# A change to a kernel

A Trainium2 kernel in raw Bass. Each change is traced through the code before it is run; then its result is given, and at the end why.

## The inputs

The reference program's inputs, by name, type and shape:

~~~text
x: float32 [6250, 128]
src: int32 [106250]
dst: int32 [106250]
edge_attr_128: float32 [106250, 128]
L0_gnn_phm_rule: float32 [4, 4, 4]
L0_gnn_W: float32 [4, 32, 32]
L0_gnn_bias: float32 [128]
L0_gnn_beta: float32 []
L1_gnn_W: float32 [128, 128]
L1_gnn_a: float32 [64]
~~~

## The kernel

This version passes the check below. Parts that the changes do not touch are left out, as marked.

~~~python
import concourse.bass as bass
from concourse import mybir
from contextlib import ExitStack
F32 = mybir.dt.float32
BF16 = mybir.dt.bfloat16
I32 = mybir.dt.int32
# ... lines 7 to 13 stand in the diff
                stage(s - lag, (s - lag) % unroll, (s - lag) // unroll)
    turns = (count - 1) // unroll
    first = -(-(max(lag for lag, _ in stages) + reach) // unroll)
    for s in range(first * unroll):
        static_step(s)
    with eng.Fori(first, turns) as i:
# ... lines 20 to 26 stand in the diff
        for lag, stage in stages:
            if 0 <= s - lag < count:
                stage(s - lag)
def apart(eng):
    eng.nop(nofuse=True)
def later(item, n):
    return not isinstance(item, int) or item >= n
def gnn_kernel(nc, x_in, src_in, dst_in, ea_in, rule_in, w0_in, bias_in, beta_in, w1_in, a_in, out):
    N, D = x_in.shape
    E = src_in.shape[0]
    PH = rule_in.shape[0]
    DB = D // PH
    HD = a_in.shape[0] // 2
    H = D // HD
    GB = 4
    GE = GB * P
    RING = 8
    NG = -(-E // (GE * RING)) * RING
# ... lines 45 to 47 left out
    NT = -(-N // P)
    LAST = N - (NT - 1) * P
    NBAT = -(-NT // GB)
    TW = D + 2 * H
    IN_BANK = 3
# ... lines 53 to 55 left out
    WIN = GE
# ... lines 57 to 60 left out
    WGT = 4
    HRING = 4
    assert NT % GB == 1 and (NBAT - 1) % WXB == 0 and WGT == WXB and NG % RING == 0
    ctx = ExitStack()
    with ctx:
        def sb(name, shape, dt=F32):
            return ctx.enter_context(nc.sbuf_tensor(name, shape, dt))
        def sem(name):
            return ctx.enter_context(nc.semaphore(name))
        def sems(name, n):
            return [sem(f"{name}{i}") for i in range(n)]
# ... lines 72 to 75 left out
        ident = sb("ident", [P, P])
# ... lines 77 to 82 left out
        head_pick = sb("head_pick", [P, H])
# ... lines 84 to 104 left out
        nodes = sb("nodes", [P, NT, D])
        hn = sb("hn", [P, 2, GB, D])
        hn_row = hn[:, :, :, :].rearrange("p u t d -> p u (t d)")
        hT = sb("hT", [P, 2, GE])
        stats = sb("stats", [P, NT, 6])
        mean_2 = sb("mean_2", [P, NT])
        spread_v = sb("spread_v", [P, NT])
        newton = sb("newton", [P, NT])
        norm = sb("norm", [P, 2, NT])
# ... lines 114 to 121 stand in the diff
        def over(buffer):
            flat = buffer[:, :, :] if len(buffer.shape) == 3 else buffer[:, :, :, :].rearrange("p a b c -> p a (b c)")
            return flat.rearrange("p a b -> p (a b)")[:, 0:CT * P].rearrange("p (t e) -> p t e", e=P)
        acc = sb("acc", [P, 2, N + WIN])
        msg = sb("msg", [P, RING, GB, TW])
        meta_g = sb("meta_g", [P, RING, 2 * GB], I32)
        flags = sb("flags", [P, 2, HALF * GE + 1], BF16)
        window = sb("window", [P, RING, GB, H])
# ... lines 130 to 132 left out
        drop = sb("drop", [P, RING])
        scale = sb("scale", [P, RING])
        carried = sb("carried", [P, 2])
        wgt = sb("wgt", [P, WGT, GB, D])
        prod = sb("prod", [P, 2, GB, D])
        onehot = sb("onehot", [P, RING, GB, P])
# ... lines 139 to 144 stand in the diff
        dst_i, prev_i, src_i = (over(b).bitcast(I32) for b in (pos, elu_e, fin))
        dst_f, src_f, start_f = (over(b) for b in (aggT, hT, seg_max))
        sums = ctx.enter_context(nc.psum_tensor("sums", [P, 2, 2, WIN], F32))
        row_psum = sums[:, 1, 0, :]
# ... lines 149 to 155 stand in the diff
        self_pool = sem("self_pool")
        pads_in = sem("pads_in")
        edges_in = sem("edges_in")
        weights_in = sem("weights_in")
        x_loaded = sems("x_loaded", LDX)
# ... lines 161 to 180 left out
        ln0_h = sems("ln0_h", WXB)
        ln0_part = sem("ln0_part")
        ln0_sum = sems("ln0_sum", WXB)
        h_stored = sems("h_stored", WXB)
# ... lines 185 to 190 left out
        mid_agg = sem("mid_agg")
        mid_out = sem("mid_out")
        mid_h = sem("mid_h")
        mid_hT_psum = sem("mid_hT_psum")
        mid_hT = sem("mid_hT")
        mid_wx_psum = sem("mid_wx_psum")
# ... lines 197 to 212 stand in the diff
                flagged=sems(f"flagged{k}_", 2),
                loaded=sems(f"loaded{k}_", (RING, 0)[k]),
                windowed=sems(f"windowed{k}_", (0, RING)[k]),
                gathered=sems(f"gathered{k}_", (HRING, RING)[k]),
# ... lines 217 to 224 left out
                weighed=sem(f"weighed{k}"),
                onehots=sem(f"onehots{k}"),
                onehotsT=sem(f"onehotsT{k}"),
                spread=sem(f"spread{k}"),
                targets=sem(f"targets{k}"),
                logits=sem(f"logits{k}"),
                multiplied=sem(f"multiplied{k}"),
                summed=sem(f"summed{k}"),
                merged=sem(f"merged{k}"),
                factored=sem(f"factored{k}"),
                acts=sem(f"acts{k}"),
            )
        L0, L1 = layer_sems(0), layer_sems(1)
        NE_DMA = 9
# ... lines 239 to 246 stand in the diff
            parts = (word % OFF, word // OFF % OFF, word // (OFF * OFF))
            return [0] + [nc.s_assert_within(eng.snap(x), 0, WIN - P, skip_runtime_bounds_check_because=
                                             "9 bits each, made by a min with WIN - P") for x in parts]
        @block.sync
        def _(sp):
# ... lines 252 to 254 left out
            for k in range(LDX - 1):
                sp.dma_start(nodes[:, k * step:(k + 1) * step, :],
# ... lines 257 to 259 left out
            sp.dma_start(nodes[0:LAST, NT - 1, :], x_in[(NT - 1) * P:N, :]).then_inc(x_loaded[LDX - 1], 16)
# ... lines 261 to 277 left out
            sp.dma_start(bias_all[:, :], bias_in.rearrange("(a d) -> a d", a=1).to_broadcast([P, D])).then_inc(weights_in, 16)
            sp.dma_start(beta[:, :], beta_in.rearrange("(a d) -> a d", a=1).to_broadcast([P, 1])).then_inc(weights_in, 16)
# ... lines 280 to 302 left out
            def store_h(b, u, use):
                sp.wait_ge(ln0_h[u], use + 1)
                if isinstance(b, int) and b == NBAT - 1:
                    sp.dma_start(h_dram[b * GE:N, :], wgt[0:LAST, u, 0, :]).then_inc(h_stored[u], 16)
                else:
                    sp.dma_start(h_dram[bass.ds(b * GE, GE), :].rearrange("(t p) d -> p t d", p=P),
                                 wgt[:, u, :, :]).then_inc(h_stored[u], 16)
            sweep(sp, NBAT, WXB, [(0, store_h)])
            def load_lists(g, s, use, k):
                half = slice(s, s + HALF)
                if later(g, RING):
                    sp.wait_ge(k["onehots"], g - (RING - HALF))
# ... lines 315 to 323 left out
                sp.dma_start(meta_g[:, half, :], meta[:, bass.ds(g, HALF), :]).then_inc(k["listed"][s // HALF], 16)
            def load_flags(g, s, k, rows):
                if later(g, RING):
                    sp.wait_ge(k["dropped"], g - (RING - HALF))
# ... lines 328 to 331 left out
            def load0(g, s, use):
                if s % HALF == 0:
                    load_lists(g, s, use, L0)
                if later(g, RING):
                    sp.wait_ge(L0["multiplied"], g - (RING - 1))
# ... lines 337 to 355 left out
            def store_wx(b, u, use):
                sp.wait_ge(mid_wx, b + 1)
                if isinstance(b, int) and b == NBAT - 1:
                    sp.dma_start(wx_dram[b * GE:N, :], msg[0:LAST, u, 0, :]).then_inc(wx_stored[u], 16)
# ... lines 360 to 362 left out
            sweep(sp, NBAT, WXB, [(0, store_wx)])
            sp.wait_ge(packed_ready, 1)
            def load1(g, s, use):
                if s % HALF == 0:
                    load_lists(g, s, use, L1)
                if isinstance(g, int) and g == 0:
                    for u in range(WXB):
                        sp.wait_ge(wx_stored[u], 16 * ((NBAT - 1 - u) // WXB + 1))
                if later(g, RING):
                    sp.wait_ge(L1["targets"], g - (RING - 1))
                first = sp.value_load(blk_row[0:1, 1, bass.ds(g * GB, 1)], min_val=0, max_val=N - 1)
                offset = offsets(sp, g)
                for b in range(GB):
                    sp.dma_start(window[:, s, b, :], wx_dram[bass.ds(first + offset[b], P), D + H:TW]).then_inc(L1["windowed"][s], 16)
            def flags1(g, s, use):
# ... lines 378 to 393 stand in the diff
            left = max(E - g * GE, 0)
            return (left >= P) + (left % P > 0)
        @block.gpsimd
        def _(pool):
# ... lines 398 to 400 left out
            pool.memset(ident[:, :], 0.0).then_inc(self_pool, 1)
# ... lines 402 to 404 left out
            pool.memset(head_pick[:, :], 0.0).then_inc(self_pool, 1)
            pool.wait_ge(self_pool, 5)
            pool.affine_select(out=ident[:, :], in_=ident[:, :], pattern=[[-1, P]], compare_op=ALU.not_equal,
# ... lines 408 to 416 left out
            pool.affine_select(out=head_spread[:, :], in_=head_spread[:, :], pattern=[[1, D]], compare_op=ALU.is_ge,
                               fill=0.0, base=0, channel_multiplier=-HD).then_inc(self_pool, 1)
            pool.wait_ge(self_pool, 10)
            pool.affine_select(out=head_mask[:, :], in_=head_mask[:, :], pattern=[[HD, H]], compare_op=ALU.is_ge,
                               fill=0.0, base=HD - 1, channel_multiplier=-1).then_inc(self_pool, 1)
            pool.affine_select(out=head_spread[:, :], in_=head_spread[:, :], pattern=[[-1, D]], compare_op=ALU.is_ge,
                               fill=0.0, base=HD - 1, channel_multiplier=HD).then_inc(self_pool, 1)
# ... lines 424 to 431 left out
            def batch_numbers(b, u, done):
                n = 1 if isinstance(b, int) and b == NBAT - 1 else GB
                apart(pool)
                pool.tensor_copy(norm_b[:, u, :, 0:n], norm[:, :, bass.ds(b * GB, n)]).then_inc(done, 1)
# ... lines 436 to 439 left out
            def residual(b, u, use):
                if u not in DVE_SLOTS:
                    pool.wait_ge(ln0_h[u], use + 1)
                    apart(pool)
                    last = isinstance(b, int) and b == NBAT - 1
                    t = GB if not last else 1
                    tiles = nodes[:, bass.ds(b * GB, t), :] if not last else nodes[:, b * GB:b * GB + 1, :]
                    pool.tensor_tensor(tiles, tiles, wgt[:, u, 0:t, :], ALU.add).then_inc(ln0_sum[u], 1)
# ... lines 448 to 451 left out
            def gather0(g, s, use):
                pool.wait_ge(L0["listed"][s // HALF], 16 * (use + 1))
                if later(g, HRING):
                    pool.wait_ge(L0["lifted"], g - (HRING - 1))
                apart(pool)
                for b in range(GB):
                    pool.indirect_dma_start(hg[:, s % HRING, b, :], None, h_dram,
                                            bass.IndirectOffsetOnAxis(ap=meta_g[:, s, b:b + 1], axis=0)
                                            ).then_inc(L0["gathered"][s % HRING], 16)
            sweep_edges(pool, [(0, gather0)])
            def polish0(b):
                w = LAST if b == NBAT - 1 else GE
# ... lines 464 to 466 left out
                pool.tensor_tensor(diff[:, b % 2, 0:w], acc[:, 1, b * GE:b * GE + w], ring_h[:, b % HRING, 0:w], ALU.mult
                                   ).then_inc(mid_near, 1)
            straight(NBAT, [(0, polish0)])
            def gather1(g, s, use):
                pool.wait_ge(L1["listed"][s // HALF], 16 * (use + 1))
                if later(g, RING):
                    pool.wait_ge(L1["multiplied"], g - (RING - 1))
                apart(pool)
                for b in range(GB):
                    pool.indirect_dma_start(msg[:, s, b, :], None, wx_dram,
                                            bass.IndirectOffsetOnAxis(ap=meta_g[:, s, b:b + 1], axis=0)
                                            ).then_inc(L1["gathered"][s], 16)
# ... lines 479 to 492 stand in the diff
                if u not in DVE_SLOTS:
                    act.wait_ge(ln0_numbers, b + 1)
# ... lines 495 to 497 left out
                    apart(act)
                    for t in range(1 if isinstance(b, int) and b == NBAT - 1 else GB):
                        ins = act.activation(wgt[:, u, t, :], nodes[:, bass.ds(b * GB + t, 1), :].rearrange("p a d -> p (a d)"),
                                             ACT.Relu, bias=norm_b[:, u, 1, t:t + 1], scale=norm_b[:, u, 0, t:t + 1])
                    ins.then_inc(ln0_h[u], 1)
            act.wait_ge(const_ready, 1)
            meta_t = meta[:, :, :].rearrange("p (t g) k -> p t g k", t=CT)
            for t in range(CT):
                act.wait_ge(table_T, 2 * t + 1)
                act.activation(meta_t[:, t, :, 0:GB], bank[2][:, 0:P].rearrange("p (g b) -> p g b", b=GB), ACT.Copy
                               ).then_inc(table_out, 1)
                act.wait_ge(table_T, 2 * t + 2)
# ... lines 510 to 524 stand in the diff
                apart(act)
                act.activation(carried[:, :], acc[:, :, bass.ds(node, 1)].rearrange("p k a -> p (k a)"), ACT.Copy,
# ... lines 527 to 537 stand in the diff
            for u in range(WXB):
                if u not in DVE_SLOTS:
                    act.wait_ge(ln0_sum[u], (NBAT - 1 - u) // WXB + 1)
            def weigh0(g, s, use):
                act.wait_ge(L0["unturned"], g + 1)
                if later(g, WGT):
                    act.wait_ge(L0["summed"], g - (WGT - 1))
                act.activation(wgt[:, s % WGT, :, :], bank[2][:, :].rearrange("p (b d) -> p b d", b=GB), ACT.Exp)
                if later(g, 1):
                    act.wait_ge(L0["multiplied"], g)
                act.activation(wgt_psum, bank[2][:, :], ACT.Exp).then_inc(L0["weighed"], 1)
                act.wait_ge(L0["dropped"], g + 1)
                act.activation(scale[:, s:s + 1], drop[:, s:s + 1], ACT.Exp).then_inc(L0["factored"], 1)
            def merge0(g, s, use):
                merge(g, s, use, L0, None)
            def lift0(g, s, use):
                turn = 2 * use + (s >= HRING)
                act.wait_ge(L0["gathered"][s % HRING], 64 * (turn + 1))
                if later(g, 1):
                    act.wait_ge(L0["added"], g)
                act.activation(row_psum, ring_h[:, s % HRING, :], ACT.Copy).then_inc(L0["lifted"], 1)
            sweep_edges(act, [(5, merge0), (0, lift0), (3, weigh0)])
            act.wait_ge(L0["merged"], NG)
            def seed0(b):
                w = LAST if b == NBAT - 1 else GE
                if b >= HRING:
                    act.wait_ge(mid_out, b - HRING + 1)
                near = ring_h[:, b % HRING, 0:w]
                act.activation(near, acc[:, 1, b * GE:b * GE + w], ACT.Ln).then_inc(mid_log, 1)
                act.wait_ge(mid_log, b + 1)
                act.activation(bank[b % HRING][:, 0:w], near, ACT.Exp, scale=-1.0)
                act.activation(near, near, ACT.Exp, scale=-1.0).then_inc(mid_seed, 1)
            straight(NBAT, [(0, seed0)])
            act.wait_ge(normed, 2)
            def h1(b):
                if b >= 2:
                    act.wait_ge(mid_hT_psum, b - 1)
                for t in range(1 if b == NBAT - 1 else GB):
                    n = b * GB + t
                    ins = act.activation(hn[:, b % 2, t, :], nodes[:, n, :], ACT.Relu,
                                         bias=norm[:, 1, n:n + 1], scale=norm[:, 0, n:n + 1])
                ins.then_inc(mid_h, 1)
            straight(NBAT, [(0, h1)])
            def weigh1(g, s, use):
# ... lines 582 to 584 left out
                act.activation(head_wgt, logit_d[:, s % 2, :], ACT.Exp).then_inc(L1["headed"], 1)
                if later(g, WGT):
                    act.wait_ge(L1["summed"], g - (WGT - 1))
                act.activation(wgt[:, s % WGT, :, :].rearrange("p b (h d) -> p (b h) d", h=H),
                               logit_d[:, s % 2, :].rearrange("p (k a) -> p k a", a=1).to_broadcast([P, GB * H, HD]),
                               ACT.Exp).then_inc(L1["weighed"], 1)
                act.activation(scale[:, s:s + 1], bank[3][:, 64 + s:65 + s], ACT.Exp).then_inc(L1["factored"], 1)
            def spread1(g, s, use):
                act.wait_ge(L1["onehotsT"], g + 1)
# ... lines 594 to 619 stand in the diff
            links = [0]
            def link(ins):
                links[0] += 1
                ins.then_inc(setup_dve, 1)
                dve.wait_ge(setup_dve, links[0])
            def statistics(b):
                apart(dve)
                for t in range(1 if isinstance(b, int) and b == NBAT - 1 else GB):
                    ins = dve.bn_stats(stats[:, bass.ds(b * GB + t, 1), :].rearrange("p a k -> p (a k)"),
                                       nodes[:, bass.ds(b * GB + t, 1), :].rearrange("p a d -> p (a d)"))
                ins.then_inc(measured, 1)
            def norm_all_nodes():
# ... lines 632 to 634 left out
                link(dve.tensor_tensor(v, stats[:, :, 2], stats[:, :, 5], ALU.add))
# ... lines 636 to 675 left out
            def h0(b, u, use):
                if u in DVE_SLOTS:
# ... lines 678 to 684 left out
                    for t in range(GB):
                        ins = dve.tensor_scalar(run_max[:, 0, t * D:(t + 1) * D],
                                                nodes[:, bass.ds(b * GB + t, 1), :].rearrange("p a d -> p (a d)"),
                                                norm_b[:, u, 0, t:t + 1], norm_b[:, u, 1, t:t + 1], ALU.mult, ALU.add)
                    ins.then_inc(ln0_part, 1)
                    dve.wait_ge(ln0_part, 3 * made + 1)
                    lnx = run_max[:, 0, :].rearrange("p (t d) -> p t d", d=D)
                    dve.tensor_scalar(wgt[:, u, :, :], lnx, 0.0, None, ALU.max).then_inc(ln0_h[u], 1)
                    tiles = nodes[:, bass.ds(b * GB, GB), :]
                    dve.scalar_tensor_tensor(tiles, lnx, 0.0, tiles, ALU.max, ALU.add).then_inc(ln0_part, 2)
# ... lines 695 to 709 left out
            dve.tensor_scalar(beta_ident[:, :], ident[:, :], beta[:, 0:1], None, ALU.mult).then_inc(beta_ready, 1)
            for j in range(2):
                ins = dve.tensor_scalar(a_heads[:, j * H:(j + 1) * H], head_mask[:, :], a_col[:, j:j + 1], None, ALU.mult)
            ins.then_inc(a_made, 1)
            dve.wait_ge(aug_psum, 1)
            dve.tensor_copy(w1_aug[:, 0:D], bank[0][:, 0:D])
            dve.tensor_copy(w1_aug[:, D:TW], bank[0][:, D:TW]).then_inc(aug_ready, 1)
            def one_hot(g, s, use, k):
                if later(g, RING):
                    dve.wait_ge(k["summed"], g - (RING - 1))
                dve.wait_ge(k["listed"][s // HALF], 16 * (use + 1))
                key = meta_g[:, s, GB:2 * GB].bitcast(F32)
                for b in range(GB):
                    ins = dve.tensor_scalar(onehot[:, s, b, :], iota_f[:, :], key[:, b:b + 1], None, ALU.is_equal)
                ins.then_inc(k["onehots"], 1)
            def segment_max(g, s, use, k, n, data):
                par = s % 2
                run = run_max[0:n, par, :] if k is L0 else head_run
                run_end = run_max[0:n, 1 - par, GE - 1:GE] if k is L0 else seg_max[0:n, 1 - par, GE - 1:GE]
                lo = s % HALF * GE
                flag = flags[0:n, s // HALF, lo:lo + GE + 1]
                dve.wait_ge(k["flagged"][s // HALF], 16 * (use + 1))
                if isinstance(g, int) and g == 0:
                    before = -BIG
                else:
                    dve.wait_ge(k["dropped"], g)
                    before = run_end
                dve.tensor_tensor_scan(run, flag[:, 0:GE], data, before, ALU.add, ALU.max
                                       ).then_inc(k["scanned"], 1)
                dve.wait_ge(k["scanned"], 2 * g + 1)
                dve.tensor_tensor_scan(seg_max[0:n, par, ::-1], flag[:, GE:0:-1], run[:, ::-1], -BIG,
                                       ALU.add, ALU.max).then_inc(k["scanned"], 1)
                dve.wait_ge(k["scanned"], 2 * g + 2)
                if not (isinstance(g, int) and g == 0):
                    if later(g, RING):
                        dve.wait_ge(k["factored"], g - (RING - 1))
                    dve.scalar_tensor_tensor(drop[0:n, s:s + 1], run_end, seg_max[0:n, par, 0:1],
                                             flag[:, 0:1], ALU.subtract, ALU.add).then_inc(k["dropped"], 1)
                else:
                    dve.memset(drop[0:n, s:s + 1], 0.0).then_inc(k["dropped"], 1)
# ... lines 750 to 758 left out
            def maxima0(g, s, use):
                par = s % 2
# ... lines 761 to 766 left out
            def products0(g, s, use):
                if later(g, 2):
                    dve.wait_ge(L0["summed"], g - 1)
                dve.wait_ge(L0["weighed"], g + 1)
                dve.tensor_tensor(prod[:, s % 2, :, :], wgt_psum.rearrange("p (b d) -> p b d", b=GB), msg[:, s, :, 0:D],
                                  ALU.mult).then_inc(L0["multiplied"], 1)
            def one_hot0(g, s, use):
                if later(g, RING):
                    dve.wait_ge(L0["summed"], g - (RING - 1))
# ... lines 776 to 778 left out
                dve.tensor_tensor(onehot[:, s, :, :], steps, key, ALU.is_equal).then_inc(L0["onehots"], 1)
# ... lines 780 to 783 left out
            def part_of_bias(ins):
                parts[0] += 1
                ins.then_inc(bias_step, 1)
# ... lines 787 to 797 left out
            dve.wait_ge(L0["merged"], NG)
            def divide0(b):
# ... lines 800 to 804 left out
                dve.scalar_tensor_tensor(ring_h[:, b % HRING, 0:w], near, -1.0, acc[:, 0, b * GE:b * GE + w],
                                         ALU.mult, ALU.mult).then_inc(mid_agg, 1)
            def finish0(b):
                last = b == NBAT - 1
# ... lines 809 to 811 left out
                tiles = nodes[0:rows, b * GB:b * GB + t, :]
# ... lines 813 to 822 left out
            def hT1(b, u, use):
# ... lines 824 to 827 left out
                dve.tensor_copy(hT[:, u % 2, 0:w], bank[u % 2][:, 0:w]).then_inc(mid_hT, 1)
            def wx1(b, u, use):
# ... lines 830 to 832 left out
                if not (isinstance(b, int) and b == NBAT - 1):
                    dve.tensor_copy(msg[:, u, IN_BANK, :], sums[:, u % 2, 1, 0:TW])
                t = 1 if isinstance(b, int) and b == NBAT - 1 else IN_BANK
                dve.tensor_copy(msg[:, u, 0:t, :], bank[2 + u % 2][:, 0:t * TW].rearrange("p (t d) -> p t d", d=TW)
                                ).then_inc(mid_wx, 1)
            sweep(dve, NBAT, WXB, [(1, hT1), (3, wx1)])
            def one_hot1(g, s, use):
                one_hot(g, s, use, L1)
            def logits1(g, s, use):
                dve.wait_ge(L1["gathered"][s], 64 * (use + 1))
                dve.wait_ge(L1["targets"], g + 1)
# ... lines 844 to 857 stand in the diff
                    dve.wait_ge(L1["weighed"], g - 1)
                dve.tensor_tensor(logit_d[:, s % 2, :], logit[:, s % WGT, :], bank[3][:, 0:GB * H], ALU.subtract
                                  ).then_inc(L1["shifted"], 1)
            def products1(g, s, use):
                if later(g, 2):
                    dve.wait_ge(L1["summed"], g - 1)
                dve.wait_ge(L1["headed"], g + 1)
                head = head_wgt.rearrange("p (b h a) -> p b h a", h=H, a=1).to_broadcast([P, GB, H, HD])
# ... lines 866 to 906 stand in the diff
            pe.wait_ge(dst_rows, 1)
            pe.matmul(bank[0][:, 0:CT], group_pick[:, :], dst_f[:, :, 0], start=True, stop=True).then_inc(base_found, 1)
            pe.wait_ge(src_rows, 1)
            pe.wait_ge(key_rows, 1)
            for t in range(CT):
                if t:
                    pe.wait_ge(table_out, 2 * t - 1)
                pe.transpose(bank[2][:, 0:P], src_f[:, t, :], ident[:, :]).then_inc(table_T, 1)
                if t:
                    pe.wait_ge(table_out, 2 * t)
                pe.transpose(bank[3][:, 0:P], dst_f[:, t, :], ident[:, :]).then_inc(table_T, 1)
            pe.wait_ge(weights_in, 16 * W_DMA)
            pe.wait_ge(a_made, 1)
            pe.transpose(bank[0][:, 0:D], w1[:, :], ident[:, :])
            pe.matmul(bank[0][:, D:TW], w1[:, :], a_heads[:, :], start=True, stop=True).then_inc(aug_psum, 1)
            pe.wait_ge(aug_ready, 1)
            pe.wait_ge(packed_ready, 1)
# ... lines 924 to 940 stand in the diff
                pe.wait_ge(L0["added"], g + 1)
                if later(g, 2):
                    pe.wait_ge(L0["shifted"], g - 1)
                for b in range(GB):
                    ins = pe.matmul(bank[s % 2][:, b * P:(b + 1) * P], msg[:, s, b, 0:D], beta_ident[:, :],
                                    start=True, stop=True)
                ins.then_inc(L0["msgT"], 1)
            def unturn0(g, s, use):
                pe.wait_ge(L0["shifted"], g + 1)
                if later(g, 1):
                    pe.wait_ge(L0["weighed"], g)
                for b in range(GB):
                    ins = pe.transpose(bank[2][:, b * P:(b + 1) * P], diff[:, s % 2, b * P:(b + 1) * P], ident[:, :])
                ins.then_inc(L0["unturned"], 1)
            def sums0(g, s, use):
                segment_sums(g, s, L0)
# ... lines 957 to 960 left out
            def layer_out(b):
                last = b == NBAT - 1
# ... lines 963 to 965 left out
                elif b == 0:
                    pe.wait_ge(L0["merged"], NG)
                pe.matmul(sums[0:rows, b % 2, 0, 0:t * D], ones_parts[:, 0:rows],
                          bias_parts[:, 0:t, :].rearrange("p t d -> p (t d)"), start=True, stop=False, skip_group_check=True)
                pe.wait_ge(mid_agg, b + 1)
                for i in range(t):
                    ins = pe.matmul(sums[0:rows, b % 2, 0, i * D:(i + 1) * D],
                                    ring_h[:, b % HRING, i * P:i * P + rows], phm[:, :, :].rearrange("p j b -> p (j b)"),
                                    start=False, stop=(i == t - 1), skip_group_check=True)
                ins.then_inc(mid_out, 1)
            straight(NBAT, [(0, layer_out)])
            def turn_h(b, u, use):
# ... lines 978 to 980 left out
                for t in range(1 if isinstance(b, int) and b == NBAT - 1 else GB):
                    ins = pe.transpose(bank[u][:, t * P:(t + 1) * P], hn[:, u, t, :], ident[:, :])
                ins.then_inc(mid_hT_psum, 1)
            def layer_in(b, u, use):
# ... lines 985 to 989 left out
                for t in range(1 if isinstance(b, int) and b == NBAT - 1 else GB):
                    where = sums[:, u, 1, 0:TW] if t == IN_BANK else bank[2 + u][:, t * TW:(t + 1) * TW]
                    ins = pe.matmul(where, hT[:, u, t * P:(t + 1) * P], w1_aug[:, :], start=True, stop=True)
                ins.then_inc(mid_wx_psum, 1)
            sweep(pe, NBAT, 2, [(1, turn_h), (2, layer_in)])
            pe.wait_ge(mid_wx, NBAT)
            def onehotT1(g, s, use):
                pe.wait_ge(L1["onehots"], g + 1)
                if later(g, 1):
                    pe.wait_ge(L1["spread"], g)
                for b in range(GB):
                    ins = pe.transpose(bank[0][:, b * P:(b + 1) * P], onehot[:, s, b, :], ident[:, :])
                ins.then_inc(L1["onehotsT"], 1)
            def targets1(g, s, use):
                pe.wait_ge(L1["spread"], g + 1)
                pe.wait_ge(L1["windowed"][s], 16 * GB * (use + 1))
# ... lines 1006 to 1012 stand in the diff
                pe.wait_ge(L1["logits"], 2 * g + 2)
# ... lines 1014 to 1020 stand in the diff
                if later(g, 1):
                    pe.wait_ge(L1["shifted"], g)
                if later(g, 1):
                    pe.wait_ge(L1["factored"], g)
                pe.matmul(bank[3][:, 64 + s:65 + s], head_spread[:, :], drop[0:H, s:s + 1], start=True, stop=True)
# ... lines 1026 to 1047 stand in the diff
    import numpy as _np
    import concourse.bacc as _bacc
    from concourse.bass_utils import run_bass_kernel_spmd as _run
# ... lines 1051 to 1063 left out
~~~

## The check

Each version is built for the chip and then run in the instruction-level simulator with its race detector on. The run must end, and the outputs must be finite and agree with the reference within bounds. A version can fail by a data race, a semaphore race, a deadlock, NaN or inf, wrong values, a read of memory that it has not written, or a refusal by the build. The simulator fills memory that was never written with NaN and refuses most reads of bytes that still belong to an earlier tile.

## Change 1, to the kernel above

~~~diff
--- before.py
+++ after.py
@@ -7,7 +7,7 @@
 ALU = mybir.AluOpType
 ACT = mybir.ActivationFunctionType
 P = 128
-def sweep(eng, count, unroll, stages, reach=2):
+def sweep(eng, count, unroll, stages, reach=2, until=None):
     def static_step(s):
         for lag, stage in stages:
             if 0 <= s - lag < count:
@@ -20,7 +20,7 @@
         for u in range(unroll):
             for lag, stage in stages:
                 stage(i * unroll + (u - lag), (u - lag) % unroll, i if u >= lag else i - 1)
-    for s in range(turns * unroll, count + max(lag for lag, _ in stages)):
+    for s in range(turns * unroll, until or count + max(lag for lag, _ in stages)):
         static_step(s)
 def straight(count, stages):
     for s in range(count + max(lag for lag, _ in stages)):
@@ -114,8 +114,9 @@
         norm_b = sb("norm_b", [P, WXB, 2, GB])
         ring_h = sb("ring_h", [P, HRING, GE])
         hg = ring_h[:, :, :].rearrange("p r (b d) -> p r b d", d=D)
-        inv_head = sb("inv_head", [P, GB * H])
+        inv_head = sb("inv_head", [P, 2, GB * H])
         aggT = ring_h[:, 2:4, :]
+        FIN = 4
         pos = sb("pos", [P, 2, GE])
         elu_e = sb("elu_e", [P, 2, GE])
         fin = sb("fin", [P, 2, GE])
@@ -139,6 +140,8 @@
         onehotT = sb("onehotT", [P, 2, GE])
         bias_hi, bias_mid, bias_lo = (hn[:, 0, i, :].bitcast(BF16)[:, 0:D] for i in range(3))
         bias_rest = hn[:, 1, 0, :]
+        res = onehot[:, 0:FIN, :, :].rearrange("p s b d -> p s (b d)")
+        above = wgt[:, :, :, :].rearrange("p s b d -> p s (b d)")
         logit_v = sb("logit_v", [P, GB * H])
         logit = sb("logit", [P, WGT, GB * H])
         logit_d = sb("logit_d", [P, 2, GB * H])
@@ -149,7 +152,9 @@
         wgt_psum = sums[:, 1, 1, :]
         head_wgt = sums[:, 1, 0, 0:GB * H]
         head_run = sums[0:H, 1, 1, :]
-        bank = [ctx.enter_context(nc.psum_tensor(f"bank{i}", [P, GE], F32)) for i in range(4)]
+        banks = ctx.enter_context(nc.psum_tensor("banks", [P, 4, GE], F32))
+        bank = [banks[:, i, :] for i in range(4)]
+        own_sums, spare_sums = sums[:, 0, :, :], banks[:, 0:2, :]
         iota_psum = bank[3][:, 0:P]
         LDX = 5
         const_ready = sem("const_ready")
@@ -197,16 +202,16 @@
         mid_wx = sem("mid_wx")
         wx_stored = sems("wx_stored", WXB)
         pads_stored = sem("pads_stored")
-        fin_num = sem("fin_num")
-        fin_den = sem("fin_den")
         fin_psum = sem("fin_psum")
         fin_inv = sem("fin_inv")
         fin_y = sem("fin_y")
         fin_neg = sem("fin_neg")
         fin_exp = sem("fin_exp")
         fin_pos = sem("fin_pos")
+        fin_above = sem("fin_above")
+        fin_sum = sem("fin_sum")
         fin_out = sem("fin_out")
-        out_stored = sems("out_stored", 2)
+        out_stored = sems("out_stored", 4)
         def layer_sems(k):
             return dict(
                 listed=sems(f"listed{k}_", 2),
@@ -239,8 +244,13 @@
         W_DMA = 3 + 2 * PH + H
         self_res = sem("self_res")
         packed_ready = sem("packed_ready")
-        def sweep_edges(eng, stages):
-            sweep(eng, NG, RING, stages, reach=RING)
+        def sweep_edges(eng, stages, until=None):
+            sweep(eng, NG, RING, stages, reach=RING, until=until)
+        def extent(b):
+            return (1, LAST) if b == NBAT - 1 else (GB, P)
+        def last(stage, back, **where):
+            g = NG - 1 - back
+            stage(g, g % RING, g // RING, **where)
         block = ctx.enter_context(nc.Block())
         def offsets(eng, g):
             word = eng.value_load(packed[0:1, bass.ds(g, 1)], min_val=0, max_val=(WIN - P) * (1 + OFF + OFF * OFF))
@@ -378,16 +388,17 @@
                 if s % HALF == 0:
                     load_flags(g, s, L1, H)
             sweep_edges(sp, [(0, load1), (2, flags1)])
-            def store_out(b, u, use):
+            def store_out(b):
+                t, r = extent(b)
                 sp.wait_ge(fin_out, b + 1)
-                if isinstance(b, int) and b == NBAT - 1:
-                    sp.dma_start(out[b * GE:N, :], fin[0:LAST, u, 0:D]).then_inc(out_stored[u], 16)
+                if t == 1:
+                    sp.dma_start(out[b * GE:N, :], res[0:r, b % FIN, 0:D]).then_inc(out_stored[b % FIN], 16)
                 else:
-                    sp.dma_start(out[bass.ds(b * GE, GE), :].rearrange("(t p) d -> p t d", p=P),
-                                 fin[:, u, :].rearrange("p (t d) -> p t d", d=D)).then_inc(out_stored[u], 16)
-            sweep(sp, NBAT, 2, [(0, store_out)])
-            for u in range(2):
-                sp.wait_ge(out_stored[u], 16 * ((NBAT + 1 - u) // 2))
+                    sp.dma_start(out[b * GE:(b + 1) * GE, :].rearrange("(t p) d -> p t d", p=P),
+                                 res[:, b % FIN, :].rearrange("p (t d) -> p t d", d=D)).then_inc(out_stored[b % FIN], 16)
+            straight(NBAT, [(0, store_out)])
+            for u in range(FIN):
+                sp.wait_ge(out_stored[u], 16 * ((NBAT - 1 - u) // FIN + 1))
         def loads0(g):
             if (g + 1) * GE <= E:
                 return 1
@@ -479,14 +490,12 @@
             for u in range(WXB):
                 pool.wait_ge(wx_stored[u], 16 * ((NBAT - 1 - u) // WXB + 1))
             sweep_edges(pool, [(0, gather1)])
-            def denominators(b, u, use):
-                if later(b, 2):
-                    pool.wait_ge(fin_psum, b - 1)
-                apart(pool)
-                w = LAST if isinstance(b, int) and b == NBAT - 1 else GE
-                pool.tensor_copy(hT[:, u, 0:w], acc[:, 1, bass.ds(b * GE, w)]).then_inc(fin_den, 1)
-            pool.wait_ge(L1["merged"], NG)
-            sweep(pool, NBAT, 2, [(0, denominators)])
+            def residual_sum(b):
+                if b % 2:
+                    pool.wait_ge(fin_above, b // 2 + 1)
+                    tiles = above[:, b % FIN, :].rearrange("p (t d) -> p t d", d=D)
+                    pool.tensor_tensor(tiles, tiles, nodes[:, b * GB:(b + 1) * GB, :], ALU.add).then_inc(fin_sum, 1)
+            straight(NBAT, [(0, residual_sum)])
         @block.scalar
         def _(act):
             def h0(b, u, use):
@@ -510,15 +519,14 @@
                 act.activation(meta_t[:, t, :, GB:2 * GB].bitcast(F32), bank[3][:, 0:P].rearrange("p (g b) -> p g b", b=GB),
                                ACT.Copy).then_inc(table_out, 1)
             sweep(act, NBAT, WXB, [(0, h0)])
-            def merge(g, s, use, k, read_out):
-                par = 0
+            def merge(g, s, use, k, read_out, where=own_sums):
                 if not (isinstance(g, int) and g == 0):
                     node = act.value_load(blk_row[0:1, 1, bass.ds(g * GB, 1)], min_val=0, max_val=N - 1)
                 act.wait_ge(k["summed"], g + 1)
                 if isinstance(g, int) and g == 0:
                     if read_out is not None:
                         act.wait_ge(read_out, NBAT)
-                    act.activation(acc[:, :, 0:WIN], sums[:, par, :, :], ACT.Copy).then_inc(k["merged"], 1)
+                    act.activation(acc[:, :, 0:WIN], where, ACT.Copy).then_inc(k["merged"], 1)
                     return
                 act.wait_ge(k["factored"], g + 1)
                 act.wait_ge(k["merged"], g)
@@ -527,11 +535,11 @@
                                scale=scale[:, s:s + 1]).then_inc(k["acts"], 1)
                 act.wait_ge(k["acts"], g)
                 apart(act)
-                act.activation(acc[:, 0, bass.ds(node, 1)], sums[:, par, 0, 0:1], ACT.Identity,
+                act.activation(acc[:, 0, bass.ds(node, 1)], where[:, 0, 0:1], ACT.Identity,
                                bias=carried[:, 0:1])
-                act.activation(acc[:, 1, bass.ds(node, 1)], sums[:, par, 1, 0:1], ACT.Identity,
+                act.activation(acc[:, 1, bass.ds(node, 1)], where[:, 1, 0:1], ACT.Identity,
                                bias=carried[:, 1:2])
-                act.activation(acc[:, :, bass.ds(node + 1, WIN - 1)], sums[:, par, :, 1:WIN], ACT.Copy
+                act.activation(acc[:, :, bass.ds(node + 1, WIN - 1)], where[:, :, 1:WIN], ACT.Copy
                                ).then_inc(k["merged"], 1)
             act.wait_ge(weights_in, 16 * W_DMA)
             act.wait_ge(blk_loaded, 16)
@@ -594,26 +602,30 @@
                 if later(g, 2):
                     act.wait_ge(L1["targets"], g - 1)
                 act.activation(onehotT[:, s % 2, :], bank[0][:, :], ACT.Copy).then_inc(L1["spread"], 1)
-            def merge1(g, s, use):
-                merge(g, s, use, L1, mid_agg)
-            sweep_edges(act, [(5, weigh1), (1, spread1), (7, merge1)])
-            def elu(b, u, use):
+            def merge1(g, s, use, where=own_sums):
+                merge(g, s, use, L1, mid_agg, where)
+            sweep_edges(act, [(5, weigh1), (1, spread1), (7, merge1)], until=NG + 2)
+            last(weigh1, 2)
+            last(merge1, 4)
+            last(weigh1, 1)
+            last(merge1, 3, where=spare_sums)
+            last(merge1, 2)
+            last(weigh1, 0)
+            last(merge1, 1, where=spare_sums)
+            last(merge1, 0)
+            def elu(b):
+                t, r = extent(b)
+                y = ring_h[0:r, b % HRING, 0:t * D]
+                below = bank[b % HRING][0:r, 0:t * D]
                 act.wait_ge(fin_y, b + 1)
-                if later(b, 2):
-                    act.wait_ge(fin_out, b - 1)
-                w = D if isinstance(b, int) and b == NBAT - 1 else GE
-                r = LAST if isinstance(b, int) and b == NBAT - 1 else P
-                act.activation(elu_e[0:r, u, 0:w], aggT[0:r, u, 0:w], ACT.Relu, scale=-1.0).then_inc(fin_neg, 1)
+                if b % 2:
+                    if b >= FIN:
+                        act.wait_ge(fin_out, b - FIN + 1)
+                    act.activation(above[0:r, b % FIN, 0:t * D], y, ACT.Relu).then_inc(fin_above, 1)
+                act.activation(below, y, ACT.Relu, scale=-1.0).then_inc(fin_neg, 1)
                 act.wait_ge(fin_neg, b + 1)
-                act.activation(elu_e[0:r, u, 0:w], elu_e[0:r, u, 0:w], ACT.Exp, scale=-1.0).then_inc(fin_exp, 1)
-            def numerators(b, u, use):
-                if later(b, 2):
-                    act.wait_ge(fin_psum, b - 1)
-                apart(act)
-                w = LAST if isinstance(b, int) and b == NBAT - 1 else GE
-                act.activation(hn_row[:, u, 0:w], acc[:, 0, bass.ds(b * GE, w)], ACT.Copy).then_inc(fin_num, 1)
-            act.wait_ge(L1["merged"], NG)
-            sweep(act, NBAT, 2, [(2, elu), (0, numerators)])
+                act.activation(below, below, ACT.Exp, scale=-1.0).then_inc(fin_exp, 1)
+            straight(NBAT, [(0, elu)])
         @block.vector
         def _(dve):
             dve.memset(nodes[:, NT - 1, :], 0.0).then_inc(node_pad, 1)
@@ -844,14 +856,14 @@
                 if later(g, 1):
                     dve.wait_ge(L1["logits"], 2 * g)
                 dve.tensor_tensor(logit_v[:, :].rearrange("p (b h) -> p b h", h=H),
-                                  bank[2][:, 0:GB * H].rearrange("p (b h) -> p b h", h=H),
+                                  bank[1][:, 0:GB * H].rearrange("p (b h) -> p b h", h=H),
                                   msg[:, s, :, D:D + H], ALU.add).then_inc(L1["logits"], 1)
                 dve.wait_ge(L1["logits"], 2 * g + 1)
                 dve.scalar_tensor_tensor(logit[:, s % WGT, :], logit_v[:, :], 0.2, logit_v[:, :], ALU.mult, ALU.max
                                          ).then_inc(L1["logits"], 1)
             def maxima1(g, s, use):
                 dve.wait_ge(L1["msgT"], g + 1)
-                segment_max(g, s, use, L1, H, bank[1][0:H, :])
+                segment_max(g, s, use, L1, H, bank[2][0:H, :])
             def shift1(g, s, use):
                 dve.wait_ge(L1["unturned"], g + 1)
                 if later(g, 2):
@@ -866,41 +878,51 @@
                 dve.tensor_tensor(prod[:, s % 2, :, :].rearrange("p b (h d) -> p b h d", h=H), head,
                                   msg[:, s, :, 0:D].rearrange("p b (h d) -> p b h d", h=H), ALU.mult
                                   ).then_inc(L1["multiplied"], 1)
-            sweep_edges(dve, [(6, products1), (3, logits1), (5, shift1), (4, maxima1), (0, one_hot1)])
-            def divide(b, u, use):
-                last = isinstance(b, int) and b == NBAT - 1
-                t = 1 if last else GB
-                w, r = t * D, (LAST if last else P)
+            sweep_edges(dve, [(6, products1), (3, logits1), (5, shift1), (4, maxima1), (0, one_hot1)], until=NG + 2)
+            last(products1, 3)
+            last(shift1, 2)
+            last(maxima1, 1)
+            last(logits1, 0)
+            last(products1, 2)
+            last(shift1, 1)
+            last(maxima1, 0)
+            last(products1, 1)
+            last(shift1, 0)
+            last(products1, 0)
+            def divide(b):
+                t, r = extent(b)
+                inv = inv_head[0:r, b % 2, 0:t * H]
+                y = ring_h[0:r, b % HRING, 0:t * D]
+                den = sums[0:r, b % 2, b // 2 % 2, 0:t * D].rearrange("p (k d) -> p k d", d=HD)[:, :, 0:1]
                 dve.wait_ge(fin_psum, b + 1)
-                if later(b, 1):
-                    dve.wait_ge(fin_y, b)
-                dve.reciprocal(inv_head[0:r, 0:t * H], bank[2 + u][0:r, 0:t * H]).then_inc(fin_inv, 1)
-                if later(b, 2):
-                    dve.wait_ge(fin_exp, b - 1)
-                    dve.wait_ge(fin_pos, b - 1)
+                dve.reciprocal(inv.rearrange("p (k a) -> p k a", a=1), den).then_inc(fin_inv, 1)
+                if b >= HRING:
+                    dve.wait_ge(fin_exp, b - HRING + 1)
+                    dve.wait_ge(fin_pos, (b - HRING) // 2 + 1)
                 dve.wait_ge(fin_inv, b + 1)
-                dve.tensor_tensor(aggT[0:r, u, 0:w].rearrange("p (k d) -> p k d", d=HD),
-                                  bank[u][0:r, 0:w].rearrange("p (k d) -> p k d", d=HD),
-                                  inv_head[0:r, 0:t * H].rearrange("p (k a) -> p k a", a=1).to_broadcast([r, t * H, HD]),
+                dve.tensor_tensor(y.rearrange("p (k d) -> p k d", d=HD),
+                                  bank[b % HRING][0:r, 0:t * D].rearrange("p (k d) -> p k d", d=HD),
+                                  inv.rearrange("p (k a) -> p k a", a=1).to_broadcast([r, t * H, HD]),
                                   ALU.mult).then_inc(fin_y, 1)
-            def finish1(b, u, use):
-                last = isinstance(b, int) and b == NBAT - 1
-                t = 1 if last else GB
-                w, r = t * D, (LAST if last else P)
-                tiles = nodes[:, b * GB:b * GB + 1, :] if last else nodes[:, bass.ds(b * GB, GB), :]
-                if later(b, 2):
-                    dve.wait_ge(fin_out, b - 1)
-                dve.wait_ge(fin_y, b + 1)
-                dve.scalar_tensor_tensor(pos[0:r, u, 0:w].rearrange("p (t d) -> p t d", d=D),
-                                         aggT[0:r, u, 0:w].rearrange("p (t d) -> p t d", d=D), 0.0, tiles[0:r],
-                                         ALU.max, ALU.add).then_inc(fin_pos, 1)
-                dve.wait_ge(fin_pos, b + 1)
+                if b % 2 == 0:
+                    if b >= FIN:
+                        dve.wait_ge(fin_out, b - FIN + 1)
+                    dve.wait_ge(fin_y, b + 1)
+                    dve.scalar_tensor_tensor(above[0:r, b % FIN, 0:t * D].rearrange("p (t d) -> p t d", d=D),
+                                             y.rearrange("p (t d) -> p t d", d=D), 0.0,
+                                             nodes[0:r, b * GB:b * GB + t, :], ALU.max, ALU.add).then_inc(fin_pos, 1)
+            def finish1(b):
+                t, r = extent(b)
+                if b % 2:
+                    dve.wait_ge(fin_sum, b // 2 + 1)
+                else:
+                    dve.wait_ge(fin_pos, b // 2 + 1)
                 dve.wait_ge(fin_exp, b + 1)
-                if later(b, 2):
-                    dve.wait_ge(out_stored[u], 16 * use)
-                dve.scalar_tensor_tensor(fin[0:r, u, 0:w], elu_e[0:r, u, 0:w], -1.0, pos[0:r, u, 0:w], ALU.add, ALU.add
-                                         ).then_inc(fin_out, 1)
-            sweep(dve, NBAT, 2, [(1, divide), (2, finish1)])
+                if b >= FIN:
+                    dve.wait_ge(out_stored[b % FIN], 16 * (b // FIN))
+                dve.scalar_tensor_tensor(res[0:r, b % FIN, 0:t * D], bank[b % HRING][0:r, 0:t * D], -1.0,
+                                         above[0:r, b % FIN, 0:t * D], ALU.add, ALU.add).then_inc(fin_out, 1)
+            straight(NBAT, [(0, divide), (2, finish1)])
         @block.tensor
         def _(pe):
             pe.wait_ge(const_ready, 1)
@@ -924,17 +946,19 @@
             for par in range(1):
                 for j in range(2):
                     ins = pe.matmul(sums[:, par, j, :], zero_row[0:1, 0:P], zero_row[0:1, :], start=True, stop=True)
-            def segment_sums(g, s, k):
+            def segment_sums(g, s, k, where=own_sums, free=0):
                 par = s % 2
                 offset = offsets(pe, g)
                 pe.wait_ge(k["onehots"], g + 1)
                 pe.wait_ge(k["multiplied"], g + 1)
+                if free:
+                    pe.wait_ge(k["weighed"], g + 1)
                 if later(g, 1):
-                    pe.wait_ge(k["merged"], g)
+                    pe.wait_ge(k["merged"], g - free)
                 for b in range(GB):
                     off = offset[b]
                     for j, (what, slot) in enumerate(((prod, par), (wgt, s % WGT))):
-                        ins = pe.matmul(sums[:, 0, j, bass.ds(off, P)], what[:, slot, b, :], onehot[:, s, b, :],
+                        ins = pe.matmul(where[:, j, bass.ds(off, P)], what[:, slot, b, :], onehot[:, s, b, :],
                                         start=(b == 0), stop=(b == GB - 1), skip_group_check=True)
                 ins.then_inc(k["summed"], 1)
             def turn0(g, s, use):
@@ -1006,7 +1030,7 @@
                 if later(g, 1):
                     pe.wait_ge(L1["logits"], 2 * g - 1)
                 for b in range(GB):
-                    ins = pe.matmul(bank[2][:, b * H:(b + 1) * H], onehotT[:, s % 2, b * P:(b + 1) * P], window[:, s, b, :],
+                    ins = pe.matmul(bank[1][:, b * H:(b + 1) * H], onehotT[:, s % 2, b * P:(b + 1) * P], window[:, s, b, :],
                                     start=True, stop=True)
                 ins.then_inc(L1["targets"], 1)
             def turn1(g, s, use):
@@ -1014,7 +1038,7 @@
                 if later(g, 1):
                     pe.wait_ge(L1["scanned"], 2 * g - 1)
                 for b in range(GB):
-                    ins = pe.transpose(bank[1][0:H, b * P:(b + 1) * P], logit[:, s % WGT, b * H:(b + 1) * H], ident[:, :])
+                    ins = pe.transpose(bank[2][0:H, b * P:(b + 1) * P], logit[:, s % WGT, b * H:(b + 1) * H], ident[:, :])
                 ins.then_inc(L1["msgT"], 1)
             def unturn1(g, s, use):
                 pe.wait_ge(L1["dropped"], g + 1)
@@ -1026,22 +1050,31 @@
                 for b in range(GB):
                     ins = pe.transpose(bank[3][:, b * H:(b + 1) * H], seg_max[0:H, s % 2, b * P:(b + 1) * P], ident[0:H, 0:H])
                 ins.then_inc(L1["unturned"], 1)
-            def sums1(g, s, use):
-                segment_sums(g, s, L1)
-            sweep_edges(pe, [(4, turn1), (1, onehotT1), (7, sums1), (2, targets1), (4, unturn1)])
-            def turn_out(b, u, use):
-                last = isinstance(b, int) and b == NBAT - 1
-                pe.wait_ge(fin_num, b + 1)
-                pe.wait_ge(fin_den, b + 1)
-                if later(b, 2):
-                    pe.wait_ge(fin_y, b - 1)
-                r = LAST if last else P
-                for t in range(1 if last else GB):
-                    pe.transpose(bank[u][0:r, t * D:(t + 1) * D], hn_row[:, u, t * P:t * P + r], ident[:, :])
-                    ins = pe.matmul(bank[2 + u][0:r, t * H:(t + 1) * H], hT[:, u, t * P:t * P + r], head_pick[:, :],
-                                    start=True, stop=True)
+            def sums1(g, s, use, where=own_sums, free=0):
+                segment_sums(g, s, L1, where, free)
+            sweep_edges(pe, [(4, turn1), (1, onehotT1), (7, sums1), (2, targets1), (4, unturn1)], until=NG + 2)
+            last(turn1, 1)
+            last(sums1, 4)
+            last(unturn1, 1)
+            last(turn1, 0)
+            pe.wait_ge(L1["spread"], NG)
+            pe.wait_ge(L1["logits"], 2 * NG)
+            last(sums1, 3, where=spare_sums, free=1)
+            last(sums1, 2, free=1)
+            last(unturn1, 0)
+            last(sums1, 1, where=spare_sums, free=1)
+            last(sums1, 0, free=1)
+            def turn_out(b):
+                t, r = extent(b)
+                if b >= HRING:
+                    pe.wait_ge(fin_out, b - HRING + 1)
+                for i in range(t):
+                    at = b * GE + i * P
+                    pe.transpose(sums[0:r, b % 2, b // 2 % 2, i * D:(i + 1) * D], acc[:, 1, at:at + r], ident[:, :])
+                    ins = pe.transpose(bank[b % HRING][0:r, i * D:(i + 1) * D], acc[:, 0, at:at + r], ident[:, :])
                 ins.then_inc(fin_psum, 1)
-            sweep(pe, NBAT, 2, [(1, turn_out)])
+            pe.wait_ge(L1["merged"], NG)
+            straight(NBAT, [(0, turn_out)])
 _INS = ["x", "src", "dst", "edge_attr_128", "L0_gnn_phm_rule", "L0_gnn_W", "L0_gnn_bias", "L0_gnn_beta",
         "L1_gnn_W", "L1_gnn_a"]
 def kernel(**inputs):
~~~

### Trace

1. Hunks in order.
- `sweep` gains `until`, which ends the static tail early.
- `inv_head` gets two slots; `FIN = 4`.
- `res` aliases `onehot` slots 0-3 and `above` aliases the four `wgt` slots.
- The four bank tensors become one `banks`; `own_sums` is `sums[:, 0]`, `spare_sums` is banks 0 and 1.
- `fin_num`/`fin_den` go, `fin_above`/`fin_sum` come, `out_stored` has four.
- `sweep_edges(until)`, `extent` and `last` are added.
- `store_out` reads `res`.
- Pool: `denominators` becomes `residual_sum`.
- ACT: `merge` takes `where`; a hand-ordered tail; new `elu`; `numerators` gone.
- DVE: logits move to bank 1, maxima to bank 2; a tail; new `divide`/`finish1`.
- PE: `segment_sums` takes `where, free`; `targets1`/`turn1` swap banks; a tail; `turn_out` reads `acc` directly.

2. Does each group run exactly once? Let n = NG, a multiple of 8. `turns*unroll` = n-8, so statics run s = n-8..n+1.
- PE at s = n+1 ends with turn1 n-3, sums1 n-6, targets1 n-1, unturn1 n-3. The tail gives turn1 n-2, n-1; sums1 n-5, n-4, n-3, n-2, n-1; unturn1 n-2, n-1.
- ACT ends with weigh1 n-4, merge1 n-6. The tail gives weigh1 n-3, n-2, n-1 and merge1 n-5..n-1.
- DVE ends with products1 n-5, shift1 n-4, maxima1 n-3, logits1 n-2. The tail adds products1 n-4..n-1, shift1 n-3..n-1, maxima1 n-2, n-1 and logits1 n-1.
Nothing is missed or doubled, and every stage stays ascending.

3. Bank swap in the loop. `targets1(g)` writes bank 1 after `logits >= 2g-1`, the first op of logits1(g-1), which is bank 1's reader. `turn1(g)` writes bank 2 after `scanned >= 2g-1`, the first scan of maxima1(g-1), which is its reader. Before the first trip, `pe.wait_ge(mid_wx, NBAT)` covers the copies out of the banks. The swap is consistent on both engines.

4. Can the tails deadlock? Run in dependency order:
- PE turn1(n-2) needs logits1(n-2) and maxima1(n-3): both in the sweep.
- DVE products1(n-4): summed n-5 and headed n-3, in the sweep. shift1(n-3): unturned n-2. maxima1(n-2): turn1(n-2). logits1(n-1): targets n.
- ACT weigh1(n-3): shift1(n-3), summed n-6.
- PE sums1(n-5): merged n-5. unturn1(n-2): dropped n-1, shifted n-2, factored n-2 from weigh1(n-3). turn1(n-1): logits 2n.
- DVE products1(n-3): summed n-4, from sums1(n-5); headed n-2. shift1(n-2): unturn1(n-2).
- ACT merge1(n-5), then weigh1(n-2).
- PE sums1(n-4): multiplied and weighed n-3, merged n-5. ACT merge1(n-4). PE sums1(n-3): merged n-4, from merge1(n-5). ACT merge1(n-3).
- DVE maxima1(n-1); PE unturn1(n-1): factored n-1 from weigh1(n-2). DVE products1(n-2): summed n-3. shift1(n-1). ACT weigh1(n-1): summed n-4.
- PE sums1(n-2): merged n-3. DVE products1(n-1): summed n-2. PE sums1(n-1): merged n-2.
- ACT merge1(n-2), merge1(n-1).
No cycle on the printed waits. The first lines of `weigh1` are left out; a wait for the previous group's products would also be met in this order.

5. Does `free=1` let a sum overwrite an unread one? sums1(n-3) into `own_sums` needs merged n-4, so merge1(n-5), the last own reader, is done. sums1(n-2) into spare needs merged n-3, so merge1(n-4), the spare reader, is done. sums1(n-1) needs merge1(n-3). Where `merged` used to imply that `wgt` was ready through ACT order, `pe.wait_ge(k["weighed"], g + 1)` now says so. ACT's tail gives the same `where` for each group as PE's: spare for n-4 and n-2. Closed.

6. Are banks 0 and 1 free when sums1(n-4) writes them? `spread >= NG` ends bank 0's reads and `logits >= 2*NG` ends bank 1's. Both stand before that call.

7. Does merge copy unwritten or NaN columns from spare? The windows may leave columns untouched. Bank 0 holds all 512 onehotT columns. Bank 1 was filled at 512 columns by `turn_h` with u = 1, then 0:GB*H by targets. All are finite. `start=(b == 0)` clears bits, not data, over the 2 KiB bank, as the Trainium skill's PSUM page says, so each group overwrites first and then adds in each of its two banks. Columns past the group's nodes held an older group's sums before the change too, and the next group's merge overwrites them from its own first node. A stale carried value is finite; its factor `scale` is computed as before.

8. `turn_out` reuses every PSUM bank after `merged >= NG`. `sums[:, 1, 0]` is `head_wgt`: products1(n-1) read it, and sums1(n-1) waited for multiplied n. `sums[:, 1, 1]` is `head_run`: unturn1(n-1) waited for dropped n, behind both scans. Bank 3: shift1(n-1) precedes products1(n-1) on DVE, and weigh1(n-1) precedes merge1(n-1) on ACT. Bank 2 was read by scans before dropped n. All ordered.

9. The final pipeline by hand. PE b = 0..3 uses `sums` pairs (0,0), (1,0), (0,1), (1,1) and banks 0..3: eight distinct banks. b = 4 waits fin_out 1, so finish1(0) is done, hence also ACT's `below` writes and DVE's den read. divide(4) waits fin_exp 1 and fin_pos 1 before rewriting `ring_h` slot 0; for b = 5, y(1) has only ACT readers, covered by fin_exp 2. finish1(0) sits at DVE step 2, so PE(4) is released before divide(4) needs it: no cycle.

10. `inv` has two slots, and the old `fin_y` wait is gone. Is reciprocal(3) over inv(1) unordered? The even branch of divide(2) waits fin_y 3, which covers the read for b = 1; divide(4) follows the same wait. Closed.

11. `above`: even b is written by DVE; odd b by ACT, then added in place by Pool after fin_above b//2+1 (b = 1→1, 3→2), then read after fin_sum b//2+1. Reuse waits fin_out b-3 on both writers. The first writes follow fin_psum, hence all PE reads of `wgt`. Would the short last batch fall to Pool at full size? `(NBAT - 1) % WXB == 0` with WXB = 4 makes the last b even, so DVE takes it with `extent`. Pool touches SBUF only, as the GPSIMD page demands.

12. `res` over `onehot`: all reads by PE are over before fin_psum. finish1(b >= 4) waits out_stored[b % 4] at 16*(b//4), the exact count of earlier stores in that slot; the next store there follows that finish. The end waits (NBAT-1-u)//4+1 match.

13. Operands and arithmetic. `finish1` and `divide` each have one PSUM input. ACT writes fp32 PSUM. `den` takes column 0 of each head from transposed `acc[:, 1]`; layer 1's weights are the same for all HD features of a head, so this replaces `head_pick`. transpose of `[P, r]` into `[0:r, D]` is in shape. max(y,0)+node plus exp(-relu(-y))-1 keeps the ELU and residual. PSUM is still 4 + 4 banks; SBUF grows by one small `inv_head` slot.

14. No fault was found. The riskiest access is the spare sums in banks 0 and 1 while the logits pipeline drains; `pe.wait_ge(L1["spread"], NG)` and `pe.wait_ge(L1["logits"], 2 * NG)` close it, with `merged >= g - free` for reuse. What remains open is left-out lines, such as the head of `weigh1`. The forecast is a pass.

Verdict before the run: it passes the check (chance of passing: 87 in 100).

### Result

The version passed the check. It also gave the right result on a Trainium2 chip.

## Why change 1 passed

A near version failed with a data race:

~~~text
RaceCondition: Single-core race (core 0)
READ(wgt) without proper synchronization with prior op WRITE(wgt) which is Activation instruction #3440, but this READ is only synchronized with Activation instructions through #3439.
Prior Instruction I-6786 : ACT Activation wait:S[summed1]>=204 out=[dt.float32@wgt_set+1536:[[2048, 128], [1, 512]]] in=[dt.float32@logit_d_set+16:[[32, 128], [1, 16], [0, 32]], 0, 1, 0] func=ActivationFunctionType.Exp  update:S[weighed1]++1
[cut]
~~~

From that version to this one:

~~~diff
--- before.py
+++ after.py
@@ -155,5 +155,5 @@
         banks = ctx.enter_context(nc.psum_tensor("banks", [P, 4, GE], F32))
         bank = [banks[:, i, :] for i in range(4)]
-        own_sums, spare_sums = sums[:, 0, :, :], banks[:, 0:3:2, :]
+        own_sums, spare_sums = sums[:, 0, :, :], banks[:, 0:2, :]
         iota_psum = bank[3][:, 0:P]
         LDX = 5
@@ -857,5 +857,5 @@
                     dve.wait_ge(L1["logits"], 2 * g)
                 dve.tensor_tensor(logit_v[:, :].rearrange("p (b h) -> p b h", h=H),
-                                  bank[2][:, 0:GB * H].rearrange("p (b h) -> p b h", h=H),
+                                  bank[1][:, 0:GB * H].rearrange("p (b h) -> p b h", h=H),
                                   msg[:, s, :, D:D + H], ALU.add).then_inc(L1["logits"], 1)
                 dve.wait_ge(L1["logits"], 2 * g + 1)
@@ -864,5 +864,5 @@
             def maxima1(g, s, use):
                 dve.wait_ge(L1["msgT"], g + 1)
-                segment_max(g, s, use, L1, H, bank[1][0:H, :])
+                segment_max(g, s, use, L1, H, bank[2][0:H, :])
             def shift1(g, s, use):
                 dve.wait_ge(L1["unturned"], g + 1)
@@ -952,4 +952,6 @@
                 pe.wait_ge(k["onehots"], g + 1)
                 pe.wait_ge(k["multiplied"], g + 1)
+                if free:
+                    pe.wait_ge(k["weighed"], g + 1)
                 if later(g, 1):
                     pe.wait_ge(k["merged"], g - free)
@@ -1029,5 +1031,5 @@
                     pe.wait_ge(L1["logits"], 2 * g - 1)
                 for b in range(GB):
-                    ins = pe.matmul(bank[2][:, b * H:(b + 1) * H], onehotT[:, s % 2, b * P:(b + 1) * P], window[:, s, b, :],
+                    ins = pe.matmul(bank[1][:, b * H:(b + 1) * H], onehotT[:, s % 2, b * P:(b + 1) * P], window[:, s, b, :],
                                     start=True, stop=True)
                 ins.then_inc(L1["targets"], 1)
@@ -1037,5 +1039,5 @@
                     pe.wait_ge(L1["scanned"], 2 * g - 1)
                 for b in range(GB):
-                    ins = pe.transpose(bank[1][0:H, b * P:(b + 1) * P], logit[:, s % WGT, b * H:(b + 1) * H], ident[:, :])
+                    ins = pe.transpose(bank[2][0:H, b * P:(b + 1) * P], logit[:, s % WGT, b * H:(b + 1) * H], ident[:, :])
                 ins.then_inc(L1["msgT"], 1)
             def unturn1(g, s, use):
~~~

The weakest place is the last group's sums. In the sweep, `(5, weigh1)` and `(7, merge1)` put weigh1(g+1) ahead of merge1(g-1) on ACT, so `merged >= g` covered the weights. The tail breaks this: `last(merge1, 2)` stands before `last(weigh1, 0)`, while sums1(NG-1) with `free=1` needs only merged NG-2, which merge1(NG-3) gives. The `multiplied` wait does not help, because products1 waits on `headed`, which the earlier `head_wgt` Exp raises.

The near version's message fits exactly. `wait:S[summed1]>=204` is `g - (WGT - 1)`, so g = 207. Slot 207 % 4 = 3 is `wgt_set+1536` (3 × 512) and 207 % 2 = 1 is `logit_d_set+16`. With NG a multiple of 8, this is the last group if NG = 208. The message names no reader instruction; it is likely sums1's matmul on `wgt`, and #3439 likely the `head_wgt` Exp.

`pe.wait_ge(k["weighed"], g + 1)` supplies the missing order, since `weighed` is incremented by that very Exp. The bank 1 and bank 2 exchange does not touch this pair. The deciding rule comes from the code and the message: a wait covers only what precedes the increment it meets.

The trace in hindsight. The forecast was right. Step 5 decided it: the `weighed` wait replaces what ACT order gave. It left unsaid that only sums1(n-1) lacks this cover: for n-4, n-3 and n-2 the merge waited for still follows the matching weigh1. Recounted: sweep ends at s = n+1, spare used by n-4 and n-2, `out_stored` totals. Step 4 rested partly on the left-out first lines of `weigh1`; the result settles that doubt, the run ending without deadlock. Step 14 ranked the spare banks riskiest, yet the near version broke on `wgt`.

To carry over. When a wait is loosened, as from `merged >= g` to `g - free`, and one engine's order is rewritten, list every buffer the old wait also covered through that order, and check each for the last group too.
